# Prologue rescheduling: filler transposes to keep the tensor engine clock up, earlier group-2 variance statistics, and a new order of the first pool and job steps

A Trainium2 kernel in raw Bass, reviewed for correctness before it was run.

## The reference

~~~python
import numpy as np
import jax
import jax.numpy as jnp
def _softmax(x, axis=-1):
    return jax.nn.softmax(x, axis=axis)
def _gelu(x):
    return jax.nn.gelu(x, approximate=True)
def _silu(x):
    return jax.nn.silu(x)
def _sigmoid(x):
    return jax.nn.sigmoid(x)
def _layernorm(x, axis=-1, eps=1e-05):
    m = jnp.mean(x, axis=axis, keepdims=True)
    v = jnp.var(x, axis=axis, keepdims=True)
    return (x - m) / jnp.sqrt(v + eps)
def _scatter_add(tgt, idx, src, axis=0):
    return tgt.at[idx].add(src)
def _segment_sum(src, seg, n):
    return jax.ops.segment_sum(src, seg, n)
kernel_name = 'mk_conv_preact_d1_conv_nchw512_r4_39bca0'
def setup_inputs(seed: int=0):
    np.random.seed(seed)
    _w = jnp.asarray
    def _rec_inputs():
        import jax
        import jax.numpy as jnp
        _gk = jax.random.key(seed)
        x = -0.000125 + 0.9999 * jax.random.normal(jax.random.fold_in(_gk, 1), (4, 128, 32, 32), jnp.float32)
        return x
    x = _rec_inputs()
    def _L0_conv_setup():
        import jax, jax.numpy as jnp
        import numpy as np
        WS = 2
        NH = 8
        def window_attn(x, Wqkv, bqkv, scale, ws=WS, nh=NH):
            B, H, W, C = x.shape
            hg, wg = (H // ws, W // ws)
            hd = C // nh
            xw = x.reshape(B, hg, ws, wg, ws, C).transpose(0, 1, 3, 2, 4, 5)
            qkv = (xw @ Wqkv + bqkv).reshape(B, hg * wg, ws * ws, 3, nh, hd)
            q, k, v = jnp.transpose(qkv, (3, 0, 1, 4, 2, 5))
            attn = jax.nn.softmax(jnp.einsum('bgnqd,bgnkd->bgnqk', q, k) * scale, axis=-1)
            o = jnp.einsum('bgnqk,bgnkd->bgnqd', attn, v)
            o = o.transpose(0, 1, 3, 2, 4).reshape(B, hg, wg, ws, ws, C)
            return o.transpose(0, 1, 3, 2, 4, 5).reshape(B, H, W, C)
        key = jax.random.key(seed)
        k1, k2, k3, k4, k5 = jax.random.split(key, 5)
        B, C, H, W = (4, 128, 32, 32)
        x = jax.random.normal(k1, (B, C, H, W), dtype=jnp.float32)
        Wqkv = jax.random.normal(k2, (C, 3 * C), dtype=jnp.float32) * 0.02
        bqkv = jax.random.normal(k3, (3 * C,), dtype=jnp.float32) * 0.02
        Wproj = jax.random.normal(k4, (C, C), dtype=jnp.float32) * 0.02
        bproj = jax.random.normal(k5, (C,), dtype=jnp.float32) * 0.02
        return {'x': x, 'Wqkv': Wqkv, 'bqkv': bqkv, 'Wproj': Wproj, 'bproj': bproj}
    _L0_conv_all = _L0_conv_setup()
    _L0_conv_in = {k: v for k, v in _L0_conv_all.items() if k in ('Wqkv', 'bqkv', 'Wproj', 'bproj')}
    del _L0_conv_all
    return {'x': x, 'L0_conv_Wqkv': _L0_conv_in['Wqkv'], 'L0_conv_bqkv': _L0_conv_in['bqkv'], 'L0_conv_Wproj': _L0_conv_in['Wproj'], 'L0_conv_bproj': _L0_conv_in['bproj']}
def reference(x, L0_conv_Wqkv, L0_conv_bqkv, L0_conv_Wproj, L0_conv_bproj):
    import jax
    import jax.numpy as jnp
    def _L0_conv_ref(x, Wqkv, bqkv, Wproj, bproj):
        import jax, jax.numpy as jnp
        import numpy as np
        WS = 2
        NH = 8
        def window_attn(x, Wqkv, bqkv, scale, ws=WS, nh=NH):
            B, H, W, C = x.shape
            hg, wg = (H // ws, W // ws)
            hd = C // nh
            xw = x.reshape(B, hg, ws, wg, ws, C).transpose(0, 1, 3, 2, 4, 5)
            qkv = (xw @ Wqkv + bqkv).reshape(B, hg * wg, ws * ws, 3, nh, hd)
            q, k, v = jnp.transpose(qkv, (3, 0, 1, 4, 2, 5))
            attn = jax.nn.softmax(jnp.einsum('bgnqd,bgnkd->bgnqk', q, k) * scale, axis=-1)
            o = jnp.einsum('bgnqk,bgnkd->bgnqd', attn, v)
            o = o.transpose(0, 1, 3, 2, 4).reshape(B, hg, wg, ws, ws, C)
            return o.transpose(0, 1, 3, 2, 4, 5).reshape(B, H, W, C)
        B, C, H, W = x.shape
        scale = (C // NH) ** (-0.5)
        xr = x.reshape(B, H, W, C)
        g = window_attn(xr, Wqkv, bqkv, scale) @ Wproj + bproj
        l = xr.reshape(B, C, H, W)
        l = l.reshape(B, C, H // 2, 2, W // 2, 2).mean(axis=(3, 5))
        h, w = (H // 2, W // 2)
        l = l.reshape(B, h, w, C)
        l = window_attn(l, Wqkv, bqkv, scale)
        l = l.reshape(B, C, h, w)
        px = jnp.pad(l, ((0, 0), (0, 0), (1, 0), (0, 0)), mode='reflect')
        lx = 0.5 * (px[:, :, :-1, :] + px[:, :, 1:, :])
        py = jnp.pad(l, ((0, 0), (0, 0), (0, 0), (0, 1)), mode='reflect')
        ly = 0.5 * (py[..., :-1] + py[..., 1:])
        l = jax.image.resize(lx + ly, (B, C, H, W), method='bilinear')
        l = l.reshape(B, H, W, C)
        return (g + l).transpose(0, 3, 1, 2)
    def _gn(v, G=32, eps=1e-05):
        B_, C_, H_, W_ = v.shape
        g = v.reshape(B_, G, C_ // G, H_, W_)
        m = jnp.mean(g, axis=(2, 3, 4), keepdims=True)
        s = jnp.var(g, axis=(2, 3, 4), keepdims=True)
        return ((g - m) / jnp.sqrt(s + eps)).reshape(v.shape)
    def _ln_c(v, eps=1e-06):
        m = jnp.mean(v, axis=1, keepdims=True)
        s = jnp.var(v, axis=1, keepdims=True)
        return (v - m) / jnp.sqrt(s + eps)
    def _ln_t(v, eps=1e-05):
        m = jnp.mean(v, axis=-1, keepdims=True)
        s = jnp.var(v, axis=-1, keepdims=True)
        return (v - m) / jnp.sqrt(s + eps)
    def _to_tokens(v):
        B_, C_, H_, W_ = v.shape
        return v.reshape(B_, C_, H_ * W_).transpose(0, 2, 1)
    def _from_tokens(t, like):
        B_, C_, H_, W_ = like.shape
        return t.transpose(0, 2, 1).reshape(B_, C_, H_, W_)
    x = x + _L0_conv_ref(_gn(x), L0_conv_Wqkv, L0_conv_bqkv, L0_conv_Wproj, L0_conv_bproj)
    return x
_drawn_inputs = setup_inputs
def setup_inputs(seed=0):
    import zlib
    import numpy as np
    out = dict(_drawn_inputs(seed))
    spreads = {}
    factors = {'L0_conv_bproj': 2.777}
    for name, (base, spread) in spreads.items():
        noise = np.random.default_rng([zlib.crc32(name.encode()), seed]).standard_normal(out[name].shape)
        drawn = base * np.exp(spread * noise) if base else spread * noise
        out[name] = jnp.asarray(drawn.astype(out[name].dtype))
    for name, factor in factors.items():
        out[name] = (out[name] * factor).astype(out[name].dtype)
    return out
~~~

## The kernel before

This version passed the check below.

~~~python
from contextlib import ExitStack
import numpy as np
import concourse.bass as bass
from concourse import mybir
ALU = mybir.AluOpType
ACT = mybir.ActivationFunctionType
AX = mybir.AxisListType
F32 = mybir.dt.float32
BF16 = mybir.dt.bfloat16
B, C, H, W = 4, 128, 32, 32
PIX = H * W
P = 128
K = PIX // P
HEADS = 8
HD = C // HEADS
GROUP = 4
EPS = 1e-5
WIN = 4
TILE_W = 128
PAIRS = WIN * WIN
NS = PAIRS * HEADS
SCALE = HD ** -0.5
DVE_QUERIES = 3
POOL_QUERIES = WIN - DVE_QUERIES
VBUF = 3
HALVES = 2
CH = C // HALVES
TOK = CH * K
PH, PW = H // 2, W // 2
KL = PH * PW // P
TILES = [(0, 0), (0, 1), (None, 0), (1, 0), (1, 1), (None, 1), (2, 0), (2, 1), (3, 0), (3, 1)]
N = len(TILES)
POOLED = [n for n, t in enumerate(TILES) if t[0] is None]
FULL = [n for n, t in enumerate(TILES) if t[0] is not None]
STATS = [(0, 1), (1, 1), (2, 2)]
LAST = B - 1
STEPS = range(-1, N + 1)
MID = {-1: [("xt", 1, 0)], 0: [("var", 2)], 2: [("xt", 2, 0)], 3: [("xt", 2, 1)], 4: [("xt", 3, 0)],
       5: [("xt", 3, 1)]}
LATE = {-1: [("mean", 2), ("xt", 1, 1), ("lt", 0)], 2: [("lt", 1)], 3: [("out", 0, 0)], 4: [("out", 0, 1)],
        5: [("out", 1, 0)], 6: [("out", 1, 1)], 8: [("out", 2, 0)], 9: [("out", 2, 1), ("begin", LAST, 0), ("begin", LAST, 1)],
        10: [("end", LAST, 0), ("end", LAST, 1)]}
PROLOGUE = [("mean", 0), ("var", 0), ("xt", 0, 0), ("xt", 0, 1), ("mean", 1), ("var", 1)]
JOBS = PROLOGUE + [j for s in STEPS for j in MID.get(s, []) + LATE.get(s, [])]
def jobs_of(kinds):
    return [j for j in JOBS if j[0] in kinds]
def resize_blocks():
    def blur(n, front):
        m = np.zeros((n, n))
        for i in range(n):
            other = (i - 1 if i else 1) if front else (i + 1 if i < n - 1 else n - 2)
            m[i, i] += 0.5
            m[i, other] += 0.5
        return m
    def double(n):
        m = np.zeros((2 * n, n))
        for i in range(n):
            m[2 * i, i] += 0.75
            m[2 * i, max(i - 1, 0)] += 0.25
            m[2 * i + 1, i] += 0.75
            m[2 * i + 1, min(i + 1, n - 1)] += 0.25
        return m
    up_y, up_x = double(PH), double(PW)
    r = np.kron(up_y @ blur(PH, True), up_x) + np.kron(up_y, up_x @ blur(PW, False))
    r = r.T.reshape(KL, P, K, P)
    used = [(k, l) for k in range(K) for l in range(KL) if r[l, :, k].any()]
    return used, np.stack([r[l, :, k] for k, l in used], 1).astype(np.float32)
def halved_scores(n):
    return n > 0
def halved_values(n):
    return n < N - 1
BLOCKS, RESIZE = resize_blocks()
def conv_attention_kernel(nc, x, w_qkv, b_qkv, w_proj, b_proj, resize, out):
    x_dram = x.rearrange("b c h w -> b c (h w)")
    out_dram = out.rearrange("b f h w -> b f (h w)")
    with ExitStack() as ctx:
        def sb(name, shape, dt=F32):
            return ctx.enter_context(nc.sbuf_tensor(name, shape, dt))
        def psum(name):
            return ctx.enter_context(nc.psum_tensor(name, [P, 512], F32))
        def sem(name):
            return ctx.enter_context(nc.semaphore(name))
        ident = sb("ident", [P, P])
        group_mean = sb("group_mean", [P, P])
        ones3 = sb("ones3", [3, P], BF16)
        half_pow = sb("half_pow", [P, B])
        w_sb = sb("w_sb", [P, 3 * C])
        wqk = sb("wqk", [P, 2, C])
        wp_sb = sb("wp_sb", [P, C])
        resize_sb = sb("resize_sb", [P, len(BLOCKS), P])
        bias3 = sb("bias3", [3, 2 * C])
        minus = sb("minus", [3, 2])
        part = sb("part", [3, 2, 2 * C], BF16)
        rest = sb("rest", [3, 2 * C])
        bias_qk = sb("bias_qk", [3, 2 * C], BF16)
        bias_v = sb("bias_v", [P, 1])
        bias_p = sb("bias_p", [P, 1])
        x_sb = sb("x_sb", [P, B, PIX])
        xn = sb("xn", [P, B, PIX])
        rows2 = sb("rows2", [P, B, H * PW])
        pooled = sb("pooled", [P, B, PH * PW])
        bn = sb("bn", [P, B, 2, 6])
        mv = sb("mv", [P, B, 2])
        gstat = sb("gstat", [P, B, 2])
        dev = sb("dev", [P, B])
        dev2 = sb("dev2", [P, B])
        gvar = sb("gvar", [P, B])
        rstd = sb("rstd", [P, B])
        xt = sb("xt", [P, B, K * C])
        lt = sb("lt", [P, 2, 2 * KL * C])
        ot = sb("ot", [P, N, 512])
        out_sb = sb("out_sb", [P, B, PIX])
        q_sb = sb("q_sb", [P, 2, POOL_QUERIES * C])
        k_sb = sb("k_sb", [P, 2, WIN * C])
        v_sb = sb("v_sb", [P, VBUF, WIN * C])
        qk = sb("qk", [P, 2, PAIRS * C])
        pv = sb("pv", [P, 2, PAIRS * C])
        st_sb = sb("st_sb", [P, 2, TILE_W])
        row_max = sb("row_max", [P, 2, WIN * HEADS])
        shifted = sb("shifted", [P, 2, NS])
        expd = sb("expd", [P, 2, NS])
        denom = sb("denom", [P, 2, WIN * HEADS])
        inv = sb("inv", [P, 2, WIN * HEADS])
        q_ps = [psum("q_ps0"), psum("q_ps1")]
        k_ps = psum("k_ps")
        v_ps = psum("v_ps")
        sm_ps = [psum("sm_ps0"), psum("sm_ps1")]
        ot_ps = psum("ot_ps")
        job_ps = psum("job_ps")
        ST, SC, PR = slice(0, TILE_W), slice(TILE_W, TILE_W + NS), slice(2 * NS, 3 * NS)
        x0_rest = sem("x0_rest")
        x_loaded = [sem(f"x_loaded{b}") for b in range(B)]
        w_loaded, bias_loaded, bv_loaded, bp_loaded, wp_loaded, resize_loaded = (
            sem("w_loaded"), sem("bias_loaded"), sem("bv_loaded"), sem("bp_loaded"), sem("wp_loaded"),
            sem("resize_loaded"))
        out_stored = sem("out_stored")
        consts_set, consts_made = sem("consts_set"), sem("consts_made")
        minus_made, bias_step, bias_made = sem("minus_made"), sem("bias_step"), sem("bias_made")
        wqk_made = sem("wqk_made")
        bn_done, mv_done, dev_done, dev2_done = (
            sem("bn_done"), sem("mv_done"), sem("dev_done"), sem("dev2_done"))
        rstd_done, xn_done, rows_done, pooled_done = sem("rstd_done"), sem("xn_done"), sem("rows_done"), sem("pooled_done")
        qk_made, kq_out, v_made, v_out = sem("qk_made"), sem("kq_out"), sem("v_made"), sem("v_out")
        qk_dve, qk_pool, st_made, st_out, s_made = (
            sem("qk_dve"), sem("qk_pool"), sem("st_made"), sem("st_out"), sem("s_made"))
        max_done, shift_done, exp_done, denom_done, inv_done, prob_done = (
            sem("max_done"), sem("shift_done"), sem("exp_done"), sem("denom_done"), sem("inv_done"), sem("prob_done"))
        pv_dve, qk_halved, pv_halved, ot_made, ot_out = (
            sem("pv_dve"), sem("qk_halved"), sem("pv_halved"), sem("ot_made"), sem("ot_out"))
        job_made, job_act, job_dve = sem("job_made"), sem("job_act"), sem("job_dve")
        OUT_FIRST = jobs_of(("out",))[0]
        ACT_JOBS = jobs_of(("xt", "lt"))
        DVE_JOBS = jobs_of(("mean", "var", "out", "begin", "end"))
        def bank(job):
            if job in ACT_JOBS:
                return ot_ps if job == ("xt", 0, 1) else v_ps
            return k_ps if job in (("begin", LAST, 1), ("end", LAST, 1)) else job_ps
        def job_read(eng, job):
            if job in ACT_JOBS:
                eng.wait_ge(job_act, ACT_JOBS.index(job) + 1)
            else:
                eng.wait_ge(job_dve, DVE_JOBS.index(job) + 1)
        xt_view = xt[:, :, :].rearrange("f b (r s T w) -> f b r s T w", r=2, s=2, T=2)
        xt_rows = xt[:, :, :].rearrange("f b (n g m) -> f b g n m", g=2, m=8)
        ot_full = ot_ps[:, :].rearrange("f (k2 s i r c4) -> f s r i k2 c4", k2=4, s=2, i=8, r=2)
        ident_full = ident[:, :].rearrange("p (a b c) -> p a b c", a=8, b=4)
        ident_chan = ident[:, :].rearrange("p (a b c) -> p a b c", a=16, b=2)
        lt_view = lt[:, :, :].rearrange("f g (r s w) -> f g r s w", r=2, s=2)
        job_pool = v_ps[:, :].rearrange("f (r s b i j) -> f b s i r j", r=2, s=2, b=2, i=8)
        ot_pool = ot_ps[:, :].rearrange("f (b s i r j) -> f s r b i j", b=2, s=2, i=8, r=2)
        ident_pool = ident[:, :].rearrange("p (a b c) -> p a b c", a=2, b=8)
        ident_pchan = ident[:, :].rearrange("p (a b c) -> p a b c", a=8, b=2)
        def tokens(n, r, s):
            b, half = TILES[n]
            return lt_view[:, half, r, s] if b is None else xt_view[:, b, r, s, half]
        def query_key_operands(n, query, queries, i):
            to = qk[:, n % 2, :].rearrange("w (d q k h) -> w q k d h", d=HD, q=WIN, k=WIN)[:, query]
            q = queries[:, i * C:(i + 1) * C].rearrange("w (d h) -> w d h", d=HD).unsqueeze(1)
            keys = k_sb[:, n % 2, :].rearrange("w (k d h) -> w k d h", k=WIN, d=HD)
            return to, q.broadcast_to([P, WIN, HD, HEADS]), keys
        block = ctx.enter_context(nc.Block())
        @block.sync
        def _(sp):
            for i in range(2):
                sp.dma_start(x_sb[:, 0, i * 512:(i + 1) * 512], x_dram[0, :, i * 512:(i + 1) * 512]).then_inc(
                    x_loaded[0] if i == 0 else x0_rest, 16)
            for b in range(1, B):
                sp.dma_start(x_sb[:, b, :], x_dram[b]).then_inc(x_loaded[b], 16)
            for b in range(B - 1):
                sp.wait_ge(job_dve, DVE_JOBS.index(("out", b, 1)) + 1)
                sp.dma_start(out_dram[b], out_sb[:, b, :]).then_inc(out_stored, 16)
            for t, job in enumerate((("begin", LAST, 1), ("end", LAST, 1))):
                sp.wait_ge(job_dve, DVE_JOBS.index(job) + 1)
                sp.dma_start(out_dram[LAST, :, t * TOK:(t + 1) * TOK],
                             out_sb[:, LAST, t * TOK:(t + 1) * TOK]).then_inc(out_stored, 16)
            sp.wait_ge(out_stored, 16 * (B + 1))
        @block.gpsimd
        def _(pool):
            nc.gpsimd.memset(ident[:, :], 0.0).then_inc(consts_set, 1)
            nc.gpsimd.memset(group_mean[:, :], 1.0 / GROUP).then_inc(consts_set, 1)
            nc.gpsimd.memset(half_pow[:, :], -0.5).then_inc(consts_set, 1)
            nc.gpsimd.memset(ones3[:, :], 1.0).then_inc(consts_set, 1)
            nc.gpsimd.memset(minus[:, :], -1.0).then_inc(consts_set, 1)
            pool.wait_ge(consts_set, 5)
            nc.gpsimd.affine_select(out=minus[:, :], in_=minus[:, :], compare_op=ALU.is_gt, fill=0.0, base=0,
                                    pattern=[[-1, 2]], channel_multiplier=1).then_inc(minus_made, 1)
            nc.gpsimd.affine_select(out=ident[:, :], in_=ident[:, :], compare_op=ALU.not_equal, fill=1.0, base=0,
                                    pattern=[[-1, P]], channel_multiplier=1).then_inc(consts_made, 1)
            gm = group_mean[:, :].rearrange("p (g c) -> p g c", c=GROUP)
            nc.gpsimd.affine_select(out=gm, in_=gm, compare_op=ALU.is_ge, fill=0.0, base=0,
                                    pattern=[[-GROUP, P // GROUP], [0, GROUP]],
                                    channel_multiplier=1).then_inc(consts_set, 1)
            pool.wait_ge(consts_set, 6)
            nc.gpsimd.affine_select(out=gm, in_=gm, compare_op=ALU.is_ge, fill=0.0, base=GROUP - 1,
                                    pattern=[[GROUP, P // GROUP], [0, GROUP]],
                                    channel_multiplier=-1).then_inc(consts_made, 1)
            def inverse_std(g):
                b0, nb = STATS[g]
                pool.wait_ge(job_dve, DVE_JOBS.index(("var", g)) + 1)
                nc.gpsimd.tensor_tensor(rstd[:, b0:b0 + nb], gvar[:, b0:b0 + nb], half_pow[:, b0:b0 + nb],
                                        ALU.pow).then_inc(rstd_done, 1)
            def average_pool(b):
                pool.wait_ge(xn_done, b + 1)
                pix = xn[:, b, :].rearrange("c (y x s) -> c s y x", s=2, x=PW)
                nc.gpsimd.tensor_tensor(rows2[:, b, :].rearrange("c (y x) -> c y x", x=PW), pix[:, 0], pix[:, 1],
                                        ALU.add).then_inc(rows_done, 1)
                pool.wait_ge(rows_done, b + 1)
                row = rows2[:, b, :].rearrange("c (y s x) -> c s y x", s=2, x=PW)
                nc.gpsimd.tensor_tensor(pooled[:, b, :].rearrange("c (y x) -> c y x", x=PW), row[:, 0], row[:, 1],
                                        ALU.add).then_inc(pooled_done, 1)
            def query_key(n):
                pool.wait_ge(kq_out, 2 * (n + 1))
                if n >= 2:
                    pool.wait_ge(st_made, n - 1)
                for i in range(POOL_QUERIES):
                    ins = nc.gpsimd.tensor_tensor(*query_key_operands(n, DVE_QUERIES + i, q_sb[:, n % 2, :], i),
                                                  ALU.mult)
                ins.then_inc(qk_pool, 1)
            def halve_scores(n):
                if not halved_scores(n):
                    return
                pool.wait_ge(qk_dve, n + 1)
                pool.wait_ge(qk_pool, n + 1)
                low, high = qk[:, n % 2, 0:HD // 2 * NS], qk[:, n % 2, HD // 2 * NS:]
                nc.gpsimd.tensor_tensor(low, low, high, ALU.add).then_inc(qk_halved, 1)
            def halve_values(n):
                if not halved_values(n):
                    return
                pool.wait_ge(pv_dve, n + 1)
                v = pv[:, n % 2, :].rearrange("w (q two kf) -> w q two kf", q=WIN, two=2)
                nc.gpsimd.tensor_tensor(v[:, :, 0], v[:, :, 0], v[:, :, 1], ALU.add).then_inc(pv_halved, 1)
            inverse_std(0)
            average_pool(0)
            inverse_std(1)
            average_pool(1)
            query_key(0)
            for s in range(-1, N):
                if s + 1 < N:
                    halve_scores(s + 1)
                if s + 2 < N:
                    query_key(s + 2)
                if s == 0:
                    inverse_std(2)
                if s in (1, 2):
                    average_pool(s + 1)
                if s >= 0:
                    halve_values(s)
        @block.scalar
        def _(act):
            act.dma_start(bias3[:, :], b_qkv[0:2 * C].unsqueeze(0).broadcast_to([3, 2 * C])).then_inc(bias_loaded, 16)
            act.dma_start(w_sb[:, :], w_qkv).then_inc(w_loaded, 16)
            act.dma_start(bias_v[:, :], b_qkv[2 * C:3 * C].rearrange("(p a) -> p a", a=1)).then_inc(bv_loaded, 16)
            act.dma_start(bias_p[:, :], b_proj.rearrange("(p a) -> p a", a=1)).then_inc(bp_loaded, 16)
            act.dma_start(wp_sb[:, :], w_proj).then_inc(wp_loaded, 16)
            act.dma_start(resize_sb[:, :, :], resize).then_inc(resize_loaded, 16)
            act.wait_ge(w_loaded, 16)
            for a in range(2):
                nc.scalar.copy(wqk[:, a, :].rearrange("c (d h) -> c d h", d=HD),
                               w_sb[:, a * C:(a + 1) * C].rearrange("c (h d) -> c d h", h=HEADS)).then_inc(wqk_made, 1)
            def read_job(job):
                act.wait_ge(job_made, JOBS.index(job) + 1)
                if job[0] == "xt":
                    _, b, half = job
                    nc.scalar.copy(xt_rows[:, b, half], bank(job)[:, :].rearrange("f (n m) -> f n m", m=8)
                                   ).then_inc(job_act, 1)
                else:
                    nc.scalar.mul(lt[:, job[1], :], bank(job)[:, :], 0.25).then_inc(job_act, 1)
            def queries_keys_out(n):
                act.wait_ge(qk_made, n + 1)
                if n >= 2:
                    act.wait_ge(qk_dve, n - 1)
                    act.wait_ge(qk_pool, n - 1)
                nc.scalar.copy(q_sb[:, n % 2, :], q_ps[n % 2][:, DVE_QUERIES * C:]).then_inc(kq_out, 1)
                nc.scalar.copy(k_sb[:, n % 2, :], k_ps[:, :]).then_inc(kq_out, 1)
            def values_out(n):
                act.wait_ge(v_made, n + 1)
                if n >= VBUF:
                    act.wait_ge(pv_dve, n - VBUF + 1)
                nc.scalar.copy(v_sb[:, n % VBUF, :], v_ps[:, :]).then_inc(v_out, 1)
            def scores_t_out(n):
                act.wait_ge(st_made, n + 1)
                if n >= 2:
                    act.wait_ge(s_made, n - 1)
                nc.scalar.copy(st_sb[:, n % 2, :], sm_ps[n % 2][:, ST]).then_inc(st_out, 1)
            def exponent(n):
                act.wait_ge(shift_done, n + 1)
                if n >= 2:
                    act.wait_ge(prob_done, n - 1)
                nc.scalar.activation(expd[:, n % 2, :], shifted[:, n % 2, :], ACT.Exp, scale=SCALE).then_inc(exp_done, 1)
            def attention_out(n):
                act.wait_ge(ot_made, n + 1)
                nc.scalar.activation(ot[:, n, :], ot_ps[:, :], ACT.Identity, bias=bias_v[:, 0:1]).then_inc(ot_out, 1)
            for job in PROLOGUE:
                if job in ACT_JOBS:
                    read_job(job)
            act.wait_ge(bv_loaded, 16)
            queries_keys_out(0)
            values_out(0)
            for s in STEPS:
                if 0 <= s < N:
                    exponent(s)
                if s + 2 < N:
                    queries_keys_out(s + 2)
                if 0 <= s - 1:
                    attention_out(s - 1)
                if s + 2 < N:
                    values_out(s + 2)
                if 0 <= s + 1 < N:
                    scores_t_out(s + 1)
                for job in MID.get(s, []) + LATE.get(s, []):
                    if job in ACT_JOBS:
                        read_job(job)
        @block.vector
        def _(dve):
            def split_bias():
                dve.wait_ge(bias_loaded, 16)
                dve.wait_ge(minus_made, 1)
                nc.vector.tensor_copy(part[:, 0, :], bias3[:, :]).then_inc(bias_step, 1)
                dve.wait_ge(bias_step, 1)
                nc.vector.scalar_tensor_tensor(out=rest[:, :], in0=part[:, 0, :], scalar=minus[:, 0:1], in1=bias3[:, :],
                                               op0=ALU.mult, op1=ALU.add).then_inc(bias_step, 1)
                dve.wait_ge(bias_step, 2)
                nc.vector.tensor_copy(part[:, 1, :], rest[:, :]).then_inc(bias_step, 1)
                dve.wait_ge(bias_step, 3)
                order = "p (h d) -> p d h"
                for a in range(2):
                    at = slice(a * C, (a + 1) * C)
                    nc.vector.scalar_tensor_tensor(
                        out=bias_qk[:, at].rearrange("p (d h) -> p d h", d=HD),
                        in0=part[:, 1, at].rearrange(order, h=HEADS), scalar=minus[:, 1:2],
                        in1=rest[:, at].rearrange(order, h=HEADS), op0=ALU.mult, op1=ALU.add).then_inc(bias_made, 1)
            def batch_stats(g):
                b0, nb = STATS[g]
                for b in range(b0, b0 + nb):
                    dve.wait_ge(x_loaded[b], 16)
                    for i in range(2):
                        if b == 0 and i == 1:
                            dve.wait_ge(x0_rest, 16)
                        nc.vector.bn_stats(bn[:, b, i, :], x_sb[:, b, i * 512:(i + 1) * 512]).then_inc(bn_done, 1)
                for b in range(b0, b0 + nb):
                    dve.wait_ge(bn_done, 2 * (b + 1))
                    nc.vector.bn_aggr(mv[:, b, :], bn[:, b, :, :].rearrange("p i s -> p (i s)")).then_inc(mv_done, 1)
            def spread(g):
                b0, nb = STATS[g]
                bs = slice(b0, b0 + nb)
                dve.wait_ge(job_made, JOBS.index(("mean", g)) + 1)
                dve.wait_ge(mv_done, b0 + nb)
                m = job_ps[:, 0:2 * nb].rearrange("p (b s) -> p b s", s=2)
                nc.vector.tensor_tensor(dev[:, bs], mv[:, bs, 0], m[:, :, 0], ALU.subtract).then_inc(dev_done, 1)
                nc.vector.tensor_copy(gstat[:, bs, :], m).then_inc(job_dve, 1)
                dve.wait_ge(dev_done, g + 1)
                nc.vector.tensor_tensor(dev2[:, bs], dev[:, bs], dev[:, bs], ALU.mult).then_inc(dev2_done, 1)
            def variance(g):
                b0, nb = STATS[g]
                bs = slice(b0, b0 + nb)
                dve.wait_ge(job_made, JOBS.index(("var", g)) + 1)
                dve.wait_ge(job_dve, DVE_JOBS.index(("mean", g)) + 1)
                nc.vector.scalar_tensor_tensor(out=gvar[:, bs], in0=job_ps[:, 0:nb], scalar=EPS, in1=gstat[:, bs, 1],
                                               op0=ALU.add, op1=ALU.add).then_inc(job_dve, 1)
            def normalise(b):
                dve.wait_ge(rstd_done, 1 + min(b, 2))
                nc.vector.tensor_scalar(xn[:, b, :], x_sb[:, b, :], gstat[:, b, 0:1], rstd[:, b:b + 1],
                                        ALU.subtract, ALU.mult).then_inc(xn_done, 1)
            def query_key(n):
                dve.wait_ge(kq_out, 2 * (n + 1))
                if n >= 2:
                    dve.wait_ge(st_made, n - 1)
                for i in range(DVE_QUERIES):
                    ins = nc.vector.tensor_tensor(*query_key_operands(n, i, q_ps[n % 2][:, :], i), ALU.mult)
                ins.then_inc(qk_dve, 1)
            def by_key(ap):
                return ap.rearrange("w (q k h) -> w q k h", q=WIN, k=WIN)
            def by_head(ap):
                return ap.rearrange("w (q h) -> w q h", q=WIN)
            def shift(n):
                dve.wait_ge(s_made, n + 1)
                sc = sm_ps[n % 2][:, SC]
                nc.vector.tensor_reduce(by_head(row_max[:, n % 2, :]),
                                        sc.rearrange("w (q k h) -> w q h k", q=WIN, k=WIN), AX.X,
                                        ALU.max).then_inc(max_done, 1)
                dve.wait_ge(max_done, n + 1)
                if n >= 2:
                    dve.wait_ge(exp_done, n - 1)
                nc.vector.tensor_tensor(by_key(shifted[:, n % 2, :]), by_key(sc),
                                        by_head(row_max[:, n % 2, :]).unsqueeze(2).broadcast_to([P, WIN, WIN, HEADS]),
                                        ALU.subtract).then_inc(shift_done, 1)
            def divide(n):
                dve.wait_ge(exp_done, n + 1)
                e = expd[:, n % 2, :]
                nc.vector.tensor_reduce(by_head(denom[:, n % 2, :]),
                                        e.rearrange("w (q k h) -> w q h k", q=WIN, k=WIN), AX.X,
                                        ALU.add).then_inc(denom_done, 1)
                dve.wait_ge(denom_done, n + 1)
                nc.vector.reciprocal(inv[:, n % 2, :], denom[:, n % 2, :]).then_inc(inv_done, 1)
                dve.wait_ge(inv_done, n + 1)
                nc.vector.tensor_tensor(by_key(sm_ps[n % 2][:, PR]), by_key(e),
                                        by_head(inv[:, n % 2, :]).unsqueeze(2).broadcast_to([P, WIN, WIN, HEADS]),
                                        ALU.mult).then_inc(prob_done, 1)
            def prob_value(n):
                dve.wait_ge(prob_done, n + 1)
                dve.wait_ge(v_out, n + 1)
                if n >= 2:
                    dve.wait_ge(ot_made, n - 1)
                shape = [P, WIN, WIN * HEADS, HD]
                p = sm_ps[n % 2][:, PR].rearrange("w (q kh) -> w q kh", q=WIN)
                v = v_sb[:, n % VBUF, :].rearrange("w (kh d) -> w kh d", d=HD)
                nc.vector.tensor_tensor(pv[:, n % 2, :].rearrange("w (q kh d) -> w q kh d", q=WIN, d=HD),
                                        p.unsqueeze(3).broadcast_to(shape), v.unsqueeze(1).broadcast_to(shape),
                                        ALU.mult).then_inc(pv_dve, 1)
            def result(job):
                kind, b, half = job
                cs = {"out": slice(0, C), "begin": slice(0, CH), "end": slice(CH, C)}[kind]
                ks = slice(half * K // 2, (half + 1) * K // 2)
                dve.wait_ge(job_made, JOBS.index(job) + 1)
                nc.vector.scalar_tensor_tensor(
                    out=out_sb[:, b, :].rearrange("f (c k) -> f c k", k=K)[:, cs, ks],
                    in0=bank(job)[:, :].rearrange("f (k c) -> f c k", c=C)[:, cs], scalar=bias_p[:, 0:1],
                    in1=x_sb[:, b, :].rearrange("f (c k) -> f c k", k=K)[:, cs, ks],
                    op0=ALU.add, op1=ALU.add).then_inc(job_dve, 1)
            def results(s):
                for job in LATE.get(s, []):
                    if job[0] in ("out", "begin", "end"):
                        result(job)
            for g in range(2):
                batch_stats(g)
                spread(g)
                variance(g)
                normalise(g)
                if g == 0:
                    split_bias()
            query_key(0)
            batch_stats(2)
            dve.wait_ge(bp_loaded, 16)
            for s in range(N + 1):
                if s < N:
                    shift(s)
                if s + 1 < N:
                    query_key(s + 1)
                if s == 0:
                    spread(2)
                    variance(2)
                if s == 1:
                    normalise(2)
                    normalise(3)
                results(s - 1)
                if s < N:
                    divide(s)
                    prob_value(s)
            results(N)
        @block.tensor
        def _(pe):
            def job_begins(job):
                earlier = [j for j in JOBS[:JOBS.index(job)] if bank(j) is bank(job)]
                if earlier:
                    job_read(pe, earlier[-1])
            def do_job(job, values_before=0):
                job_begins(job)
                if values_before and bank(job) is v_ps:
                    pe.wait_ge(v_out, values_before)
                kind = job[0]
                if kind == "mean":
                    b0, nb = STATS[job[1]]
                    pe.wait_ge(mv_done, b0 + nb)
                    ins = nc.tensor.matmul(job_ps[:, 0:2 * nb], group_mean[:, :],
                                           mv[:, b0:b0 + nb, :].rearrange("p b s -> p (b s)"), start=True, stop=True)
                elif kind == "var":
                    b0, nb = STATS[job[1]]
                    pe.wait_ge(dev2_done, job[1] + 1)
                    ins = nc.tensor.matmul(job_ps[:, 0:nb], group_mean[:, :], dev2[:, b0:b0 + nb], start=True,
                                           stop=True)
                elif kind == "xt":
                    _, b, half = job
                    pe.wait_ge(xn_done, b + 1)
                    to = bank(job)[:, :].rearrange("f (r s n k2 c4) -> f k2 s n r c4", r=2, s=2, n=16, k2=2)
                    for i in range(4):
                        k = 4 * half + i
                        ins = nc.tensor.matmul(to[:, i // 2, i % 2], xn[:, b, k * P:(k + 1) * P], ident_chan,
                                               is_transpose=True, start=True, stop=True, skip_group_check=True)
                elif kind == "lt":
                    g = job[1]
                    pe.wait_ge(pooled_done, 2 * (g + 1))
                    for i in range(2):
                        for k in range(KL):
                            ins = nc.tensor.matmul(job_pool[:, i, k], pooled[:, 2 * g + i, k * P:(k + 1) * P],
                                                   ident_pchan, is_transpose=True, start=True, stop=True,
                                                   skip_group_check=True)
                else:
                    _, b, half = job
                    low = POOLED[b // 2]
                    tiles = [TILES.index((b, t)) for t in range(HALVES)]
                    if kind != "end":
                        blocks = [i for i, (k, _) in enumerate(BLOCKS) if k // (K // 2) == half]
                        pe.wait_ge(ot_out, low + 1)
                        for i in blocks:
                            k, l = BLOCKS[i]
                            at = (k - half * K // 2) * C
                            low_ot = ot[:, low, :].rearrange("f (b l c) -> f b l c", b=2, l=KL)[:, b % 2, l]
                            ins = nc.tensor.matmul(bank(job)[:, at:at + C], resize_sb[:, i, :], low_ot,
                                                   start=(i == blocks[0]), stop=True, skip_group_check=True)
                    for t in {"out": (0, 1), "begin": (0,), "end": (1,)}[kind]:
                        pe.wait_ge(ot_out, tiles[t] + 1)
                        ins = nc.tensor.matmul(
                            bank(job)[:, :].rearrange("f (k t c) -> f t k c", t=HALVES, c=CH)[:, t], wp_sb[:, :],
                            ot[:, tiles[t], :].rearrange("f (h k c) -> f h k c", h=2, c=CH)[:, half],
                            start=False, stop=True, skip_group_check=True)
                ins.then_inc(job_made, 1)
            def queries_keys(n):
                if n >= 2:
                    pe.wait_ge(qk_dve, n - 1)
                if n >= 1:
                    pe.wait_ge(kq_out, 2 * n)
                b, half = TILES[n]
                if b is None:
                    pe.wait_ge(job_act, ACT_JOBS.index(("lt", half)) + 1)
                else:
                    pe.wait_ge(job_act, ACT_JOBS.index(("xt", b, 1)) + 1)
                for a, bank in ((0, q_ps[n % 2]), (1, k_ps)):
                    nc.tensor.matmul(bank[:, :].rearrange("w (q f) -> w q f", q=WIN), ones3[:, :],
                                     bias_qk[:, a * C:(a + 1) * C].unsqueeze(1).broadcast_to([3, WIN, C]),
                                     start=True, stop=True, skip_group_check=True)
                for r in range(2):
                    for s in range(2):
                        at = (2 * r + s) * C
                        for a, bank in ((0, q_ps[n % 2]), (1, k_ps)):
                            ins = nc.tensor.matmul(bank[:, at:at + C], tokens(n, r, s), wqk[:, a, :], start=False,
                                                   stop=True, skip_group_check=True)
                ins.then_inc(qk_made, 1)
            def values(n, jobs_before):
                if n >= 1:
                    pe.wait_ge(v_out, n)
                if jobs_before:
                    pe.wait_ge(job_act, jobs_before)
                for r in range(2):
                    for s in range(2):
                        at = (2 * r + s) * C
                        ins = nc.tensor.matmul(v_ps[:, at:at + C], tokens(n, r, s), w_sb[:, 2 * C:3 * C],
                                               start=True, stop=True, skip_group_check=True)
                ins.then_inc(v_made, 1)
            def sum_scores(n):
                if halved_scores(n):
                    pe.wait_ge(qk_halved, sum(map(halved_scores, range(n + 1))))
                else:
                    pe.wait_ge(qk_dve, n + 1)
                    pe.wait_ge(qk_pool, n + 1)
                terms = HD // 2 if halved_scores(n) else HD
                if n >= 2:
                    pe.wait_ge(pv_dve, n - 1)
                for d in range(terms):
                    ins = nc.tensor.matmul(sm_ps[n % 2][:, ST], qk[:, n % 2, d * NS:(d + 1) * NS], ident[:, :], is_transpose=True,
                                           start=(d == 0), stop=(d == terms - 1))
                ins.then_inc(st_made, 1)
            def turn_scores(n):
                pe.wait_ge(st_out, n + 1)
                nc.tensor.transpose(sm_ps[n % 2][:, SC], st_sb[:, n % 2, :], ident[:, :]).then_inc(s_made, 1)
            def sum_values(n):
                if halved_values(n):
                    pe.wait_ge(pv_halved, sum(map(halved_values, range(n + 1))))
                else:
                    pe.wait_ge(pv_dve, n + 1)
                terms = WIN // 2 if halved_values(n) else WIN
                if n >= 1:
                    pe.wait_ge(ot_out, n)
                dst, eye = (ot_pool, ident_pool) if TILES[n][0] is None else (ot_full, ident_full)
                pv_n = pv[:, n % 2, :].rearrange("w (q k f) -> w q k f", q=WIN, k=WIN)
                for r in range(2):
                    for s in range(2):
                        for k in range(terms):
                            ins = nc.tensor.matmul(dst[:, s, r], pv_n[:, 2 * r + s, k], eye, is_transpose=True,
                                                   start=(k == 0), stop=(k == terms - 1), skip_group_check=True)
                ins.then_inc(ot_made, 1)
            pe.wait_ge(consts_made, 2)
            for job in PROLOGUE[:4]:
                do_job(job)
            pe.wait_ge(wqk_made, 2)
            pe.wait_ge(bias_made, 2)
            queries_keys(0)
            do_job(PROLOGUE[4])
            pe.wait_ge(w_loaded, 16)
            values(0, 0)
            do_job(PROLOGUE[5])
            turned = 2
            for s in STEPS:
                if s + 2 < N:
                    queries_keys(s + 2)
                if 0 <= s - 1:
                    sum_values(s - 1)
                if s + 2 < N:
                    values(s + 2, turned)
                if 0 <= s + 1 < N:
                    sum_scores(s + 1)
                for job in MID.get(s, []):
                    do_job(job, min(s + 3, N))
                if 0 <= s + 1 < N:
                    turn_scores(s + 1)
                for job in LATE.get(s, []):
                    if job == OUT_FIRST:
                        pe.wait_ge(wp_loaded, 16)
                        pe.wait_ge(resize_loaded, 16)
                    do_job(job, min(s + 3, N))
                turned += sum(job in ACT_JOBS for job in MID.get(s, []) + LATE.get(s, []))
def kernel(**inputs):
    import concourse.bacc as bacc
    from concourse.bass_utils import run_bass_kernel_spmd
    nc = bacc.Bacc("TRN2", target_bir_lowering=False, num_devices=1)
    names = ["x", "L0_conv_Wqkv", "L0_conv_bqkv", "L0_conv_Wproj", "L0_conv_bproj"]
    arrays = {f"in_{name}": np.ascontiguousarray(inputs[name]) for name in names}
    arrays["in_resize"] = RESIZE
    args = [nc.dram_tensor(name, a.shape, F32, kind="ExternalInput").ap() for name, a in arrays.items()]
    args.append(nc.dram_tensor("out_0", (B, C, H, W), F32, kind="ExternalOutput").ap())
    conv_attention_kernel(nc, *args)
    r = run_bass_kernel_spmd(nc, [arrays], core_ids=[0])
    return r.results[0]["out_0"]
~~~

## The change

The change shortens the start of the kernel. It fills tensor-engine idle time in the prologue with throwaway identity transposes into `ot_ps`, which carries no attention output yet, so that the PE clock is already raised when real work arrives. The group-2 statistics move earlier: `("var", 2)` joins the end of `LATE[-1]`, and DVE runs `spread(2)` before the first `shift`. The pool engine starts `query_key(0)` before `average_pool(1)`, and the PE runs `("var", 1)` before `values(0, 0)`.

~~~diff
--- before.py
+++ after.py
@@ -34,13 +34,14 @@
 FULL = [n for n, t in enumerate(TILES) if t[0] is not None]
 STATS = [(0, 1), (1, 1), (2, 2)]
 LAST = B - 1
 STEPS = range(-1, N + 1)
-MID = {-1: [("xt", 1, 0)], 0: [("var", 2)], 2: [("xt", 2, 0)], 3: [("xt", 2, 1)], 4: [("xt", 3, 0)],
+MID = {-1: [("xt", 1, 0)], 2: [("xt", 2, 0)], 3: [("xt", 2, 1)], 4: [("xt", 3, 0)],
        5: [("xt", 3, 1)]}
-LATE = {-1: [("mean", 2), ("xt", 1, 1), ("lt", 0)], 2: [("lt", 1)], 3: [("out", 0, 0)], 4: [("out", 0, 1)],
+LATE = {-1: [("mean", 2), ("xt", 1, 1), ("lt", 0), ("var", 2)], 2: [("lt", 1)], 3: [("out", 0, 0)], 4: [("out", 0, 1)],
         5: [("out", 1, 0)], 6: [("out", 1, 1)], 8: [("out", 2, 0)], 9: [("out", 2, 1), ("begin", LAST, 0), ("begin", LAST, 1)],
         10: [("end", LAST, 0), ("end", LAST, 1)]}
+WARM = {0: 12, 2: 4, 4: 3}
 PROLOGUE = [("mean", 0), ("var", 0), ("xt", 0, 0), ("xt", 0, 1), ("mean", 1), ("var", 1)]
 JOBS = PROLOGUE + [j for s in STEPS for j in MID.get(s, []) + LATE.get(s, [])]
 def jobs_of(kinds):
     return [j for j in JOBS if j[0] in kinds]
@@ -251,10 +252,10 @@
                 nc.gpsimd.tensor_tensor(v[:, :, 0], v[:, :, 0], v[:, :, 1], ALU.add).then_inc(pv_halved, 1)
             inverse_std(0)
             average_pool(0)
             inverse_std(1)
+            query_key(0)
             average_pool(1)
-            query_key(0)
             for s in range(-1, N):
                 if s + 1 < N:
                     halve_scores(s + 1)
                 if s + 2 < N:
@@ -451,14 +452,15 @@
             query_key(0)
             batch_stats(2)
             dve.wait_ge(bp_loaded, 16)
             for s in range(N + 1):
+                if s == 0:
+                    spread(2)
                 if s < N:
                     shift(s)
                 if s + 1 < N:
                     query_key(s + 1)
                 if s == 0:
-                    spread(2)
                     variance(2)
                 if s == 1:
                     normalise(2)
                     normalise(3)
@@ -587,18 +589,22 @@
                         for k in range(terms):
                             ins = nc.tensor.matmul(dst[:, s, r], pv_n[:, 2 * r + s, k], eye, is_transpose=True,
                                                    start=(k == 0), stop=(k == terms - 1), skip_group_check=True)
                 ins.then_inc(ot_made, 1)
+            def keep_warm(n):
+                for _ in range(n):
+                    nc.tensor.transpose(ot_ps[:, 0:P], ident[:, :], ident[:, :])
             pe.wait_ge(consts_made, 2)
-            for job in PROLOGUE[:4]:
+            for n, job in enumerate(PROLOGUE[:5]):
+                if n in WARM:
+                    keep_warm(WARM[n])
                 do_job(job)
             pe.wait_ge(wqk_made, 2)
             pe.wait_ge(bias_made, 2)
             queries_keys(0)
-            do_job(PROLOGUE[4])
+            do_job(PROLOGUE[5])
             pe.wait_ge(w_loaded, 16)
             values(0, 0)
-            do_job(PROLOGUE[5])
             turned = 2
             for s in STEPS:
                 if s + 2 < N:
                     queries_keys(s + 2)
~~~

## The check

The check is the build for the chip, then a run in the instruction-level simulator with its race detector on. The run must end, and the outputs must be finite and agree with the reference within bounds. The ways it can end:

A. it passes
B. a data race: two accesses to the same memory (SBUF, PSUM or DRAM) that nothing orders, a PSUM bank conflict among them
C. a semaphore race: a wait that different increments can meet, or an increment or clear that is not ordered with a wait and can change what the wait sees
D. deadlock or hang: instructions wait on each other for ever, whether the build finds the cycle, the simulator stops, or the run times out
E. NaN or inf turns up in an output or on the way
F. wrong values: finite, but they differ from the reference by more than the check allows
G. a read of memory that was never written or still holds another tile's data, or an access out of bounds
H. the build refuses the kernel: no space, an operand or instruction that the hardware rules do not allow, or a check of the builder such as low-precision accumulation
I. the chip stops the program with an error

## The review, before the run

**Filler transposes in `ot_ps` (highest risk).** `keep_warm` writes `ot_ps[:, 0:P]` with no wait and no increment. It runs before prologue jobs 0, 2 and 4 (`WARM = {0: 12, 2: 4, 4: 3}`).

- Before job 0, 12 transposes run. `pe.wait_ge(consts_made, 2)` orders them after both writers of the constants, and nobody reads `ot_ps` yet. Safe.
- Before job 2, 4 transposes run. Jobs 0 and 1 live in `job_ps`, so `ot_ps` still has no reader. Safe.
- Before job 4, 3 transposes run. Job 3 is `("xt", 0, 1)`, and `bank` says `return ot_ps if job == ("xt", 0, 1) else v_ps`. So `ot_ps` is not idle in the prologue.

The third case in order: PE writes all 512 columns of `ot_ps` in job 3 and raises `job_made` to 4. ACT's `read_job(("xt", 0, 1))` waits for `job_made >= 4`, then copies `bank(job)[:, :]`, the whole bank. That copy raises `job_act` to 2.

PE does not wait for `job_act` before the 3 transposes. The first PE wait on it at 2 is in `queries_keys(0)`, after job 4. The waits inside `do_job(PROLOGUE[4])` (`job_dve` and `mv_done`) also come after `keep_warm`, and they do not concern `ot_ps`.

So the ACT read of columns 0:128 and the PE write of the same columns are unordered. ACT must also finish copying `("xt", 0, 0)` first, so PE probably gets there first. In the layout `(r s n k2 c4)`, columns 0:128 are exactly r=0, s=0. Those tokens for the second half of image 0 would become identity rows.

The Trainium skill's PSUM page also says that two engines on one bank and quadrant at once collide. The race detector should report this pair before any comparison of values.

**Later use of `ot_ps`.** `sum_values(0)` comes after `queries_keys(0)`, which waits for `job_act >= 2`. That orders it after the ACT copy. Safe.

**Job numbering.** PE still issues prologue jobs 0..5 in `JOBS` order, so `job_made` counts match. Moving `("var", 2)` leaves `DVE_JOBS` as mean0, var0, mean1, var1, mean2, var2, and DVE increments in that order. `turned` counts only ACT jobs and is unaffected.

**`job_ps` reuse.**
- `("var", 1)` waits for `job_dve >= 3`.
- `("mean", 2)` waits for 4.
- `("var", 2)` waits for 5 and `dev2_done >= 3`.
- `("out", 0, 0)` waits for 6.

All the `job_dve` waits are covered by `job_begins`.

**Deadlock.**
- `spread(2)` now precedes `shift(0)`. It needs `("mean", 2)`, which PE reaches after `turn_scores(0)`. That needs only `st_out`, from ACT, and nothing from `shift(0)`.
- `("var", 2)` follows `("lt", 0)`, which needs `pooled_done >= 2`. Pool supplies it after `query_key(0)`.
- `query_key(0)` needs `kq_out >= 2`, hence `queries_keys(0)`, hence `bias_made >= 2`. `split_bias` runs at g=0.
- `average_pool(1)` needs `xn_done >= 2`, through `("var", 1)` and `inverse_std(1)`, which Pool runs before `query_key(0)`.
- `variance(2)` needs `("var", 2)`, whose ACT and Pool inputs do not depend on it. No cycle.

**`v_ps`.** `values(0, 0)` still follows `queries_keys(0)`, so the ACT copy of `("xt", 0, 0)` is done. `("xt", 1, 0)` onwards keep their `v_out` and `job_act` waits. Safe.

**Pool reorder.** `query_key(0)` and `average_pool(1)` touch disjoint buffers, and the `rows_done` and `pooled_done` counts keep their order. Safe.

**Build rules and shapes.** The transpose call has the form of the one in `turn_scores`: 128 fp32 columns within one bank, operands initialised. PE overwriting its own earlier filler is in order.

**Numerics.** The rescheduled statistics use the same operations, so only the overwritten `ot_ps` columns could change a value.

The least trusted place is `keep_warm(WARM[n])` at n=4, directly after the job that fills `ot_ps`.

Chances: A 3%, B 91%, C 1%, D 1%, E 0.5%, F 2.5%, G 0.5%, H 0.4%, I 0.1%.

Forecast: B

## The result

The version failed with a data race.

~~~text
PsumBankConflict: PSUM bank conflict (core 0): Activation READ(ot_ps) and the earlier PE WRITE(ot_ps) both use PSUM bank 6, partitions 0-31, and nothing orders them: the earlier instruction is PE instruction #29 and engine Activation is only synchronized with PE instructions through #26. Two engines may not access one 2048-byte PSUM bank within the same 32-partition quadrant at the same time, reads included and whether or not their bytes overlap (here partitions 0-127 on PE and 0-127 on Activation): the bank is one single-ported RAM per partition and the hardware does not arbitrate. On trn2 the NEFF runs to completion and NRT reports TRAINIUM_NC_ERROR_TYPE_PSUM_COLLISION (NRT_EXEC_COMPLETED_WITH_ERR, code 1004), a colliding read can return corrupted data and a colliding Activation or DVE write is mostly dropped; measured for every pairing of a PE write, an Activation read or write and a DVE read or write in one block, clean across quadrants and across banks. Order the two with a semaphore wait, or put them on different banks. (neuron-cc's scheduler fences such pairs, in a pass concourse does not run; Tile serializes the accesses to each PSUM bank.)
Prior Instruction I-678 :  PE Matmult out=[dt.float32@ot_ps_set:[[512, 128], [1, 128]]] in=[dt.float32@ident_set:[[128, 128], [1, 128]], dt.float32@ident_set:[[128, 128], [1, 128]]] start_tensor_calc=True stop_tensor_calc=True is_transpose=True tile_size=(128, 128) tile_position=(0, 0) 
Current Instruction I-192 : ACT TensorCopy wait:S[job_made]>=4 out=[dt.float32@xt_set+8:[[4096, 128], [16, 64], [1, 8]]] in=[dt.float32@ot_ps_set:[[512, 128], [1, 512]]]  update:S[job_act]++1
Prior Instruction Traceback:
  File
~~~

## The repair

A later version passed the same check. Against the failing version:

~~~diff
--- before.py
+++ after.py
@@ -592,7 +592,7 @@
                 ins.then_inc(ot_made, 1)
             def keep_warm(n):
                 for _ in range(n):
-                    nc.tensor.transpose(ot_ps[:, 0:P], ident[:, :], ident[:, :])
+                    nc.tensor.transpose(sm_ps[1][:, ST], ident[:, :], ident[:, :])
             pe.wait_ge(consts_made, 2)
             for n, job in enumerate(PROLOGUE[:5]):
                 if n in WARM:
~~~

## Why

**The lines.** The filler writes an accumulator that the prologue also uses for data:

`nc.tensor.transpose(ot_ps[:, 0:P], ident[:, :], ident[:, :])`

It has no wait and runs before jobs 0, 2 and 4, by `WARM = {0: 12, 2: 4, 4: 3}`. The data user is named in `bank`: `return ot_ps if job == ("xt", 0, 1) else v_ps`. That job is `PROLOGUE[3]`, directly before the third group of fillers.

**The count.** Counting PE transposes and matmuls in program order:

- The 12 fillers before job 0 are 1 to 12.
- `("mean", 0)` is 13 and `("var", 0)` is 14.
- The 4 fillers before job 2 are 15 to 18.
- `("xt", 0, 0)` is 19 to 22, in `v_ps`.
- `("xt", 0, 1)` is 23 to 26, in `ot_ps`. The last one raises `job_made` to 4.
- The 3 fillers before job 4 are 27 to 29.

The message gives these two numbers. Activation is synchronised "through #26" because its copy carries `wait:S[job_made]>=4`. The conflicting write is "PE instruction #29", the last of the three fillers.

**Order of events.** PE finishes job 3 and goes straight on to 27, 28 and 29. ACT, released by `job_made` at 4, copies all 512 columns of `ot_ps` into `xt` and only then raises `job_act` to 2. PE first waits for that value in `queries_keys(0)`, which comes after the fillers and after job 4. `job_begins` guards real jobs against this reuse, but `keep_warm` does not go through it.

So the ACT read and the PE write of the same bank and quadrants are unordered. In the recorded run PE came first: its write is the "earlier" instruction. The other two groups of fillers are ordered before the read, since 1 to 18 lie below 26.

**The repair.** It changes one line: the target becomes `sm_ps[1][:, ST]`. That is a separate PSUM tensor with a bank of its own.

No other engine touches `sm_ps[1]` in the prologue. Its first reader is `scores_t_out(1)`, which waits for `st_made` at 2. PE raises that only after `sum_scores(1)`, whose transposes into the same columns follow the fillers in PE's own order and overwrite them. `turn_scores(1)` and `divide(1)` write other columns later, each behind its own semaphore chain.

The repair therefore removes the sharing itself and does not merely silence the check. The filler's values are overwritten before anyone reads them.

**Lines with nothing to do with it.** The repaired version keeps the moved `("var", 2)`, the early `spread(2)`, the Pool order, the PE order of `("var", 1)` and `values(0, 0)`, and `WARM` itself, and it passes.

**Not settled.** The run stopped at the conflict, so no output values of the failing version are shown. Waiting for `job_act >= 2` before the third group should also order the pair, but PE would then idle for that wait; not run. No timing is shown, so whether the fillers raise the clock as intended is open.

## On a chip

It can do harm on a chip. The Trainium skill's PSUM page reports that a TensorE write overlapping a ScalarE read on one bank and quadrant raises a collision error (status 1004) and can corrupt the read. If the fillers finish before the copy without overlap, the code shows ACT copying their identity pattern from columns 0:128 as tokens with no error at all; neither outcome was run here.

## The review in hindsight

The forecast was right, and so was the cause. The deciding step was not treating `ot_ps` as idle just because attention output starts later. The review looked up `bank`, found the special case for `("xt", 0, 1)`, and then asked which PE wait on `job_act` precedes the third group of fillers. It placed the first such wait in `queries_keys(0)`, after the fillers. It also cleared the groups of 12 and 4 separately, which the message bears out.

It guessed that PE gets there first, which matches the recorded order.

One phrase on the damage can be read two ways. The review speaks of "Those tokens for the second half of image 0". The second index of an `xt` job selects pixel blocks 4 to 7, and `xt_rows` interleaves these in groups of 8 columns through both tiles of the image. The affected tokens (r=0, s=0) would be spread over both tiles. The phrase is right for the job's own half, blocks 4 to 7, and wrong only if read as one tile of the image. This does not touch the verdict.

## What to carry to other kernels

Throwaway work is still a write: when filler instructions are added to a kernel, list every user of the target buffer at that point, including special cases that borrow it early. If a group of fillers follows a job that another engine still has to read, look for the wait on that reader's semaphore before the fillers, not somewhere after them. On PSUM check by bank and quadrant, because two engines' accesses to disjoint columns of one bank and quadrant can collide as well. Before moving fillers to another bank, check every other engine's reads and writes of that bank around them, check whether an accumulation group is open there, and check that the columns they touch are overwritten before a reader is released. The repaired version meets these checks with `sm_ps[1]`.
